# A change to a kernel

A Trainium2 kernel in raw Bass. Each change is traced through the code before it is run; then its result is given, and at the end why.

## The inputs

The reference program's inputs, by name, type and shape:

~~~text
x: float32 [625, 256]
src: int32 [20000]
dst: int32 [20000]
L0_gnn_W_l: float32 [256, 256]
L0_gnn_W_r: float32 [256, 256]
L0_gnn_b_r: float32 [256]
L0_mix_Wqkv: float32 [768, 256]
L0_mix_bqkv: float32 [768]
L0_mix_Wproj: float32 [256, 256]
L0_mix_bproj: float32 [256]
L0_mix_temperature: float32 [1, 8, 1, 1]
L0_ffn_W1: float32 [256, 1024]
L0_ffn_b1: float32 [1024]
L0_ffn_Wg: float32 [1024, 8]
L0_ffn_bg: float32 [8]
L0_ffn_Wd: float32 [8, 1024, 256]
L0_ffn_bd: float32 [8, 256]
~~~

## The kernel

This version passes the check below. Parts that the changes do not touch are left out, as marked.

~~~python
from contextlib import ExitStack
import concourse.bass as bass
from concourse import mybir
F32 = mybir.dt.float32
F16 = mybir.dt.float16
BF16 = mybir.dt.bfloat16
I32 = mybir.dt.int32
U32 = mybir.dt.uint32
ALU = mybir.AluOpType
ACT = mybir.ActivationFunctionType
AX = mybir.AxisListType
P = 128
LN_EPS = 1e-5
NORM_EPS = 1e-12
def gps_layer(nc, x, edges, w_qkv, b_qk, b_v, w_lr, b_r, w_proj, b_proj, temp,
              w1, b1, wg, bg, wd, bd, rows_sorted, out):
    N, C = out.shape
    TP = 125
    T = N // TP
    KC = C // P
    NCH = edges.shape[2]
    GC = 5
    NG = NCH // GC
    NP = NG // 2
    OHB = 7
    OHW = TP * (T - 1) + P
    H = temp.shape[1]
    D = C // H
    HG = P // D
    SC2 = float(D) ** 0.5
    SC = SC2 ** 0.5
    HID = w1.shape[2]
    KH = HID // P
    E = bg.shape[0]
    HALF = [(0, (N + 1) // 2), ((N + 1) // 2, N)]
    HW = HALF[0][1]
    BANK = 512
    SPLIT = [(0, BANK), (BANK, N)]
    EB = 4
    EVEN = 112
    assert EB <= T
    assert N == T * TP and NG * GC == NCH and H == 2 * HG
    with ExitStack() as ctx:
        def sb(name, shape, dt=F32):
            return ctx.enter_context(nc.sbuf_tensor(name, shape, dt))
        def sem(name):
            return ctx.enter_context(nc.semaphore(name))
        ps = ctx.enter_context(nc.psum_tensor("ps", [P, 8, BANK], F32))
        psf = ps[:, :, :].rearrange("p b n -> p (b n)")
        x_all = sb("x_all", [P, T, C])
        x_sb = x_all[0:TP]
        edges_sb = sb("edges_sb", [P, 2, NCH], I32)
        src_i, dst_i = edges_sb[0:TP, 0], edges_sb[0:TP, 1]
        wqkv_sb = sb("wqkv_sb", [P, KC, 3 * C])
# ... lines 55 to 68 left out
        WD = E * KH * C
        OH = OHB * 2 * GC * OHW // 2
        BIG = 2 * KH * N
# ... lines 72 to 79 left out
        ones_c = sb("ones_c", [P, P])
        sc2_col = sb("sc2_col", [P, 1])
        root = sb("root", [P, 1])
        base_col = sb("base_col", [P, 1])
        zeros = sb("zeros", [TP, BANK], BF16)
        thr = sb("thr", [TP, T + 1])
        erank = sb("erank", [TP, E])
        src_f = sb("src_f", [TP, NCH])
        dst_f = sb("dst_f", [TP, NCH])
        half_src = sb("half_src", [TP, NCH])
        tile_of = sb("tile_of", [1, T, NG])
        edge_tiles = sb("edge_tiles", [1, 2, T - 1, NG])
        between = sb("between", [1, T, NG])
        span = sb("span", [1, NG])
        two_code = sb("two_code", [1, NG])
        more_code = sb("more_code", [1, NG])
        ones_col = sb("ones_col", [TP, 1], BF16)
        pair_hi = sb("pair_hi", [1, NP])
        flags = sb("flags", [1, NP], I32)
        more = sb("more", [1, T, NG], I32)
        at_sb = sb("at_sb", [P, T * N])
        QB = P + 1
# ... lines 102 to 104 left out
        ge = at_sb[0:TP, 2 * T * C:2 * T * C + (T - 1) * NCH // 2].bitcast(BF16).rearrange("p (k g j) -> p k g j", k=T - 1, j=GC)
# ... lines 106 to 111 left out
        RW = C + rows_sorted.shape[1]
        row = sb("row", [TP, T, RW])
        RK = rows_sorted.shape[1]
# ... lines 115 to 119 left out
        bn = sb("bn", [TP, T, 6])
        mv = sb("mv", [TP, T, 2])
        rstd = sb("rstd", [TP, T])
        xn = x2n
        xnT = sb("xnT", [P, KC, N])
        xb = sb("xb", [TP, T, C])
        qk = qk_sb[0:TP, :].rearrange("p (t b c) -> p t b c", t=T, c=QB)
        sq = at_sb[0:TP, 0:T * 2 * C].rearrange("p (t c) -> p t c", t=T)
        vz = sb("vz", [TP, T, 2 * C])
        v = vz[:, :, 0:C]
        z = vz[:, :, C:2 * C]
        nrm = sb("nrm", [TP, T, 2, H])
        MA = sb("MA", [P, 2, P])
# ... lines 133 to 137 left out
        NGB = 4
# ... lines 139 to 142 left out
        PW = N + N % 2
# ... lines 144 to 146 left out
        A = at_sb[0:TP, :].rearrange("p (t n) -> p t n", t=T)
        AT = big[0:TP, 0:T * N].rearrange("p (s n) -> p s n", s=T)
# ... lines 149 to 166 left out
        STEPS = T + E - 1
# ... lines 168 to 177 left out
        in_wqkv = sem("in_wqkv")
# ... lines 179 to 188 left out
        ranks_ready = sem("ranks_ready")
        consts_ready = sem("consts_ready")
        node_ready = sem("node_ready")
        pool_chain = sem("pool_chain")
        dve_chain = sem("dve_chain")
        flag_rows = sem("flag_rows")
        flag_sum = sem("flag_sum")
        flags_ready = sem("flags_ready")
        oh_ready = sem("oh_ready")
        steps_ready = sem("steps_ready")
        wg_zero = sem("wg_zero")
        AT_ps = sem("AT_ps")
        AT_copied_a = sem("AT_copied_a")
# ... lines 202 to 215 left out
        var_ready = sem("var_ready")
        std_ready = sem("std_ready")
        xn_ready = sem("xn_ready")
# ... lines 219 to 225 left out
        half_ready = sem("half_ready")
        sums_ready = sem("sums_ready")
        xT_ps = sem("xT_ps")
        xT_copied = sem("xT_copied")
        qkv_ps = sem("qkv_ps")
        qk_ready = sem("qk_ready")
        vz_ready = sem("vz_ready")
        flag_read = sem("flag_read")
# ... lines 234 to 269 left out
        AW = TP + 1
        TW = (T - 1) * TP
        def a_last(t):
            return ps[:, 5 + t // 4, P * (t % 4):P * (t % 4) + AW]
        def sum_parts():
            for t in range(T):
                yield cum[:, t, 0:TW + 1], ps[0:TP, t, 0:TW + 1]
            yield cum[:, 0:4, TW + 1:N + 1], ps[0:TP, 5, :].rearrange("p (t n) -> p t n", n=P)[:, :, 1:AW]
            yield cum[:, 4, TW + 1:N + 1], ps[0:TP, 6, 1:AW]
        ACT_SUMS = (0, 2)
        def at_block(s, t):
            return ps[0:TP, s, TP * t:TP * (t + 1)] if t < 4 else ps[0:TP, 5 + s // 4, TP * (s % 4):TP * (s % 4 + 1)]
        def at_parts():
            for s in range(T):
                yield AT[:, s, 0:TW], ps[0:TP, s, 0:TW]
            yield AT[:, 0:4, TW:N], ps[0:TP, 5, 0:TW].rearrange("p (s n) -> p s n", n=TP)
            yield AT[:, 4, TW:N], ps[0:TP, 6, 0:TP]
        def act_steps(g):
            return 3
        QKV_BANKS = (7, 4, 5, 6)
        PAIR = 256
        JOB_M = 0
        JOB_QKT = JOB_M + 1
        JOB_U = JOB_QKT + T
        JOB_N = JOB_U + 4
        JOBS = JOB_N + 4
        FIRST = 4
        assert NG == 2 * NP and NG == FIRST + 2 * JOBS
        AHEAD = OHB + 1
        halves = [(hg, hf) for hg in range(2) for hf in range(2)]
        def groups_past(job):
            return [g for g in (AHEAD + 2 * job, AHEAD + 2 * job + 1) if g < NG]
        def x_bank(j):
            return ps[:, 4 + j, :]
        def x2T_bank(t):
            return ps[:, (4, 5, 6, 4, 5)[t], 0:KC * TP].rearrange("p (c n) -> p c n", c=KC)
        RP_BANKS = ((0, 7), (2, 1))
        ACT_AT = (0, 1, 2, 4)
        TOKENS = (range(0, 3), range(3, T))
        def columns(part):
            return TP * TOKENS[part][0], TP * (TOKENS[part][-1] + 1)
        def fa_bank(part, k):
            lo, hi = columns(part)
            return ps[:, (2, 1, 3, 0)[k % 4], 0:hi - lo]
        def lgT_bank(part):
            lo, hi = columns(part)
            return ps[:, 6 + part, 0:hi - lo]
        def lg_bank(part):
            return ps[0:TP, 4 + part, 0:E * len(TOKENS[part])]
        def f_at(k):
            return 2 * BANK * (k % 2)
        FIRST_PARTS = ((0, KH // 2), (KH // 2, KH - 1), (KH - 1, KH))
        units = [(hg, hf, m, pr) for hg in range(2) for hf in range(2) for m in range(T) for pr in range(2)]
        SLOTS = 3
        block = ctx.enter_context(nc.Block())
        @block.sync
        def _(sp):
            sp.dma_start(edges_sb[:, :, :], edges).then_inc(in_e, 16)
            sp.wait_ge(in_x, 16)
            sp.dma_start(wqkv_sb[:, :, :], w_qkv).then_inc(in_wqkv, 16)
            sp.dma_start(bqk_all[:, :], b_qk.partition_broadcast(P)).then_inc(in_bqk, 16)
            sp.dma_start(wlr_sb[:, :, :], w_lr).then_inc(in_wlr, 16)
            sp.dma_start(br_all[:, :], b_r.partition_broadcast(P)).then_inc(in_bias, 16)
            sp.dma_start(bproj_all[:, :], b_proj.partition_broadcast(P)).then_inc(in_bias, 16)
            sp.dma_start(temp_all[:, :], temp.partition_broadcast(P)).then_inc(in_bias, 16)
            sp.dma_start(bv_sb[:, :], b_v).then_inc(in_bv, 16)
            sp.dma_start(wproj_sb[:, :, :], w_proj).then_inc(in_wproj, 16)
            sp.dma_start(w1_sb[:, :, :], w1).then_inc(in_w1, 16)
            sp.dma_start(b1_sb[:, :], b1).then_inc(in_gate, 16)
            sp.wait_ge(wg_zero, 1)
            sp.dma_start(wg_sb[:, :, 0:E], wg).then_inc(in_gate, 16)
            sp.dma_start(bg_col[0:E, :], bg).then_inc(in_gate, 16)
            sp.wait_ge(A_ready, T + 1)
            for e in range(E):
                sp.dma_start(wd_sb[:, e, :, :], wd[:, e, :, :]).then_inc(in_wd, 16)
            sp.wait_ge(xs_ready, 1)
            sp.dma_start(bd_all, bd.partition_broadcast(TP)).then_inc(in_bd, 16)
            sp.wait_ge(rows_sent, 16 * T)
            by_row = rows_sorted.rearrange("(t p) c -> p t c", p=TP)
            sp.dma_start(kept[0:EVEN], by_row[0:EVEN]).then_inc(rows_back, 16)
            sp.dma_start(kept[EVEN:TP], by_row[EVEN:TP]).then_inc(rows_back, 16)
        @block.gpsimd
        def _(pool):
            made = [0]
            def step(ins):
                made[0] += 1
                ins.then_inc(pool_chain, 1)
                pool.wait_ge(pool_chain, made[0])
            nc.gpsimd.memset(zeros[:, :], 0.0).then_inc(zeros_ready, 1)
            nc.gpsimd.memset(ones_col[:, :], 1.0)
            step(nc.gpsimd.iota(node_ids[:, :], pattern=[[1, OHW]], base=0, channel_multiplier=0,
                                allow_small_or_imprecise_dtypes=True))
            step(nc.gpsimd.iota(ids_m1[:, :], pattern=[[1, OHW]], base=-1, channel_multiplier=0,
                                allow_small_or_imprecise_dtypes=True))
            nc.gpsimd.iota(thr[:, :], pattern=[[TP, T + 1]], base=0, channel_multiplier=0,
                           allow_small_or_imprecise_dtypes=True).then_inc(ids_ready, 1)
            step(nc.gpsimd.memset(ident[:, :], 0.0))
            nc.gpsimd.affine_select(out=ident[:, :], in_=ident[:, :], compare_op=ALU.not_equal, fill=1.0,
                                    base=0, pattern=[[-1, P]], channel_multiplier=1).then_inc(ident_ready, 1)
            step(nc.gpsimd.memset(ones_c[:, :], 1.0))
            nc.gpsimd.iota(erank[:, :], pattern=[[-1, E]], base=E, channel_multiplier=0,
                           allow_small_or_imprecise_dtypes=True).then_inc(ranks_ready, 1)
            step(nc.gpsimd.memset(base_col[:, :], 2.0 * N * SC2 * SC2))
            step(nc.gpsimd.memset(qk[:, :, 2:4, P:QB], 1.0))
# ... lines 374 to 387 left out
            step(nc.gpsimd.iota(tile_of[:, :, :], pattern=[[1, T], [0, NG]], base=0, channel_multiplier=0,
                                allow_small_or_imprecise_dtypes=True))
            pool.wait_ge(flag_read, 1)
            step(nc.gpsimd.tensor_tensor(edge_tiles[:, :, 0:2], edge_tiles[:, :, 0:2], edge_tiles[:, :, 2:4], ALU.add))
            step(nc.gpsimd.tensor_tensor(edge_tiles[:, :, 0], edge_tiles[:, :, 0], edge_tiles[:, :, 1], ALU.add))
            first, last = edge_tiles[:, 0, 0], edge_tiles[:, 1, 0]
            step(nc.gpsimd.tensor_tensor(span[:, :], last, first, ALU.subtract))
            step(nc.gpsimd.tensor_scalar(two_code[:, :], span[:, :], 0.0, 8.0, ALU.is_gt, ALU.mult))
            step(nc.gpsimd.tensor_scalar(more_code[:, :], span[:, :], 1.0, 128.0, ALU.is_gt, ALU.mult))
            step(nc.gpsimd.tensor_tensor(two_code[:, :], two_code[:, :], last, ALU.mult))
            step(nc.gpsimd.tensor_tensor(more_code[:, :], more_code[:, :], first, ALU.add))
            step(nc.gpsimd.tensor_tensor(two_code[:, :], two_code[:, :], more_code[:, :], ALU.add))
            step(nc.gpsimd.tensor_tensor(between[:, :, :], tile_of[:, :, :], first[:, None, :].broadcast_to([1, T, NG]),
                                         ALU.subtract))
            step(nc.gpsimd.tensor_tensor(tile_of[:, :, :], last[:, None, :].broadcast_to([1, T, NG]), tile_of[:, :, :],
                                         ALU.subtract))
            step(nc.gpsimd.tensor_scalar(between[:, :, :], between[:, :, :], 0.0, None, ALU.is_gt))
            step(nc.gpsimd.tensor_scalar(tile_of[:, :, :], tile_of[:, :, :], 0.0, None, ALU.is_gt))
            step(nc.gpsimd.tensor_tensor(tile_of[:, :, :], tile_of[:, :, :], between[:, :, :], ALU.mult))
            by_pair = two_code[:, :].rearrange("o (p w) -> o p w", w=2)
            step(nc.gpsimd.tensor_scalar(pair_hi[:, :], by_pair[:, :, 1], float(PAIR), None, ALU.mult))
            step(nc.gpsimd.tensor_tensor(pair_hi[:, :], pair_hi[:, :], by_pair[:, :, 0], ALU.add))
            nc.gpsimd.tensor_copy(flags[:, :], pair_hi[:, :])
            nc.gpsimd.tensor_copy(more[:, :, :], tile_of[:, :, :]).then_inc(flags_ready, 1)
            pool.wait_ge(A_done, 1)
            pool.wait_ge(vz_ready, T)
            step(nc.gpsimd.tensor_tensor(v_sum, v[:, 0, :], v[:, 1, :], ALU.add))
            for t in range(2, T - 1):
                step(nc.gpsimd.tensor_tensor(v_sum, v_sum, v[:, t, :], ALU.add))
# ... lines 417 to 422 left out
            nc.gpsimd.iota(node, pattern=[[TP, T]], base=0, channel_multiplier=1,
                           allow_small_or_imprecise_dtypes=True).then_inc(node_ready, 1)
            pool.wait_ge(node_ready, 1)
            pool.wait_ge(pos_ready, 1)
# ... lines 427 to 431 left out
                nc.gpsimd.indirect_dma_start(out, bass.IndirectOffsetOnAxis(node_u[:, t:t + 1], 0),
                                             x2[:, t, :], None).then_inc(out_sent, 16)
            pool.wait_ge(out_sent, 16 * T)
        @block.scalar
        def _(act):
            act.dma_start(x_all[:, :, :], x).then_inc(in_x, 16)
            act.wait_ge(root_ready, 1)
            nc.scalar.activation(root[:, :], root[:, :], ACT.Sqrt)
            def step_rows(g, first, last):
                for j in range(first, last):
                    ins = nc.scalar.activation(oh[:, g % OHB, 0, j, :], ids_m1[:, :], ACT.Sign,
                                               bias=half_src[:, g * GC + j:g * GC + j + 1])
                return ins
            def fill(g):
                if g >= OHB:
                    act.wait_ge(oh_free, g - OHB + 1)
                step_rows(g, 0, act_steps(g)).then_inc(steps_ready, 1)
            def fill_past(job):
                for g in groups_past(job):
                    fill(g)
            def square(t):
                act.wait_ge(qk_ready, t + 1)
                nc.scalar.activation(sq[:, t, :].rearrange("p (b c) -> p b c", b=4), qk[:, t, :, 0:P], ACT.Square
                                     ).then_inc(sq_ready, 1)
            act.wait_ge(ids_ready, 1)
            act.wait_ge(half_ready, 1)
            step_rows(0, 0, 2)
            act.wait_ge(var_ready, 1)
            nc.scalar.activation(rstd[:, :], rstd[:, :], ACT.Sqrt).then_inc(std_ready, 1)
            step_rows(0, 2, act_steps(0)).then_inc(steps_ready, 1)
            for j in range(3):
                own = slice(2 * TP * j, min(2 * TP * (j + 1), N))
                act.wait_ge(xT_ps, j + 1)
                nc.scalar.copy(xnT[:, :, own], x_bank(j)[:, 0:KC * (own.stop - own.start)].rearrange(
                    "p (c n) -> p c n", c=KC)).then_inc(xT_copied, 1)
            for t in range(T):
                fill(1 + t)
                square(t)
            for t in range(T):
                act.wait_ge(qkv_ps, T + t + 1)
                nc.scalar.copy(vz[:, t, 0:2 * C], ps[0:TP, QKV_BANKS[(T + t) % 4], :]).then_inc(vz_ready, 1)
                if t == 0:
                    act.wait_ge(sums_ready, 1)
                    nc.scalar.activation(nrm[:, :, 0, :], nrm[:, :, 0, :], ACT.Sqrt, scale=SC2)
                    nc.scalar.activation(nrm[:, :, 1, :], nrm[:, :, 1, :], ACT.Sqrt).then_inc(std_ready, 1)
            for g in range(T + 1, AHEAD):
                fill(g)
            fill_past(JOB_M)
            for j in range(T):
                act.wait_ge(b7_full, JOB_QKT + j + 1)
                nc.scalar.copy(qkT[:, 4 * TP * j:4 * TP * (j + 1)], ps[:, 7, 0:4 * TP]).then_inc(b7_free, 1)
                fill_past(JOB_QKT + j)
            for j in range(4):
                fill_past(JOB_U + j)
            act.wait_ge(consts_ready, 1)
            for j, (hg, hf) in enumerate(halves):
                lo, hi = HALF[hf]
                act.wait_ge(b7_full, JOB_N + j + 1)
                nc.scalar.activation(rn[:, hg, lo:hi], ps[:, 7, 0:hi - lo], ACT.Identity, bias=base_col[:, :]
                                     ).then_inc(b7_free, 1)
                fill_past(JOB_N + j)
            act.wait_ge(A_done, 1)
            for n, (sums, banks) in enumerate(sum_parts()):
                if n in ACT_SUMS:
                    nc.scalar.copy(sums, banks).then_inc(A_copied_a, 1)
            for u, (hg, hf, m, pr) in enumerate(units):
                lo, hi = HALF[hf]
                w = hi - lo
                act.wait_ge(s_ps, u + 1)
                if u >= NGB:
                    act.wait_ge(g_used, (u - NGB) // 2 + 1)
                b = 2 * (u % SLOTS)
                nc.scalar.activation(gsq[:, u % NGB, :, 0:w], ps[0:TP, b:b + 2, 0:w], ACT.Square,
                                     bias=sc2_col[0:TP, :]).then_inc(g_ready, 1)
            for n, (counts, blocks) in enumerate(at_parts()):
                if n in ACT_AT:
                    act.wait_ge(AT_ps, min(n + 1, T))
                    nc.scalar.copy(counts, blocks).then_inc(AT_copied_a, 1)
            def root_of(t):
                act.wait_ge(var2_ready, t + 1)
                nc.scalar.activation(rstd[:, t:t + 1], rstd[:, t:t + 1], ACT.Sqrt).then_inc(std2_ready, 1)
            def x2T_copy(t):
                act.wait_ge(x2T_ps, t + 1)
                nc.scalar.copy(x2nT[:, :, TP * t:TP * (t + 1)], x2T_bank(t)).then_inc(x2T_ready, 1)
            root_of(0)
            root_of(1)
# ... lines 518 to 521 left out
            nc.scalar.activation(root[:, :], root[:, :], ACT.Gelu)
            act.wait_ge(in_gate, 48)
            for part in range(2):
                lo, hi = columns(part)
                for k in range(KH):
                    act.wait_ge(fa_ps, KH * part + k + 1)
                    nc.scalar.activation(hT[:, k, lo:hi], fa_bank(part, k), ACT.Gelu, bias=b1_sb[:, k:k + 1]
                                         ).then_inc(ha_ready, 1)
                    if part == 0 and k == 1:
                        x2T_copy(T - 1)
            act.wait_ge(ex_in, 2)
            nc.scalar.activation(ex[:, :, :], lg[:, :, :], ACT.Exp).then_inc(ex_ready, 1)
            for c in range(KC):
                act.wait_ge(xsT_ps, c + 1)
                nc.scalar.copy(x2nT[:, c, :], psf[:, 1024 * c:1024 * c + N]).then_inc(xsT_ready, 1)
            for k in range(KH):
                act.wait_ge(f_ps, k + 1)
                nc.scalar.activation(hT[:, k, :], psf[:, f_at(k):f_at(k) + N], ACT.Gelu, bias=b1_sb[:, k:k + 1]
                                     ).then_inc(h_ready, 1)
            act.wait_ge(stair_ready, 1)
            act.wait_ge(h_ready, KH)
            for n in range(EB, STEPS):
                first = act.value_load(stair[0:1, 1, n:n + 1], max_val=(T - 1) * TP)
                act.wait_ge(e_ps, n - EB + 1)
                nc.scalar.copy(hT_step[:, n % EB, :, :], hT[:, :, bass.ds(first, TP)]).then_inc(hT_staged, 1)
        @block.vector
        def _(dve):
            made = [0]
            def step(ins):
                made[0] += 1
                ins.then_inc(dve_chain, 1)
                dve.wait_ge(dve_chain, made[0])
            nc.vector.memset(root[:, :], 1.0).then_inc(root_ready, 1)
            step(nc.vector.memset(sc2_col[:, :], SC2))
            step(nc.vector.memset(bg_col[:, :], 0.0))
            nc.vector.memset(wg_sb[:, :, :], 0.0).then_inc(wg_zero, 1)
            dve.wait_ge(in_e, 16)
            nc.vector.tensor_copy(src_f[:, :], src_i[:, :])
            step(nc.vector.tensor_copy(dst_f[:, :], dst_i[:, :]))
            nc.vector.tensor_scalar(half_src[:, :], src_f[:, :], -1.0, 0.5, ALU.mult, ALU.add).then_inc(half_ready, 1)
            dve.wait_ge(in_x, 16)
            for t in range(T):
                ins = nc.vector.bn_stats(bn[:, t, :], x_sb[:, t, :])
            step(ins)
            for t in range(T):
                ins = nc.vector.bn_aggr(mv[:, t, :], bn[:, t, :])
            step(ins)
            nc.vector.tensor_scalar(rstd[:, :], mv[:, :, 1], LN_EPS, None, ALU.add).then_inc(var_ready, 1)
            for k in range(1, T):
                ins = nc.vector.tensor_scalar(ge[:, k - 1].rearrange("p g j -> p (g j)"), dst_f[:, :], float(TP * k), None,
                                              ALU.is_ge)
            ins.then_inc(flag_rows, 1)
            dve.wait_ge(std_ready, 1)
            step(nc.vector.reciprocal(rstd[:, :], rstd[:, :]))
            for t in range(T):
                nc.vector.tensor_scalar(xn[:, t, :], x_sb[:, t, :], mv[:, t, 0:1], rstd[:, t:t + 1],
                                        ALU.subtract, ALU.mult).then_inc(xn_ready, 1)
            dve.wait_ge(ids_ready, 1)
            def fill(g):
                if g >= OHB:
                    dve.wait_ge(oh_free, g - OHB + 1)
                for j in range(GC):
                    col = g * GC + j
                    ins = nc.vector.tensor_scalar(oh[:, g % OHB, 1, j, :], node_ids[:, :], dst_f[:, col:col + 1], None,
                                                  ALU.is_equal)
                    if j >= act_steps(g):
                        ins = nc.vector.tensor_scalar(oh[:, g % OHB, 0, j, :], ids_m1[:, :], src_f[:, col:col + 1], 2.0,
                                                      ALU.is_ge, ALU.mult)
                ins.then_inc(oh_ready, 1)
            def fill_past(job):
                for g in groups_past(job):
                    fill(g)
            def biased(t):
                dve.wait_ge(qkv_ps, t + 1)
                nc.vector.tensor_tensor(qk[:, t, :, 0:P], ps[0:TP, QKV_BANKS[t % 4], :].rearrange("p (b c) -> p b c", b=4),
                                        bqk_sb[:, :].rearrange("p (b c) -> p b c", b=4), ALU.add).then_inc(qk_ready, 1)
            def head_sums(t):
                dve.wait_ge(sq_ready, t + 1)
                return nc.vector.tensor_reduce(nrm[:, t].rearrange("p w h -> p (w h)"),
                                               sq[:, t, :].rearrange("p (h d) -> p h d", d=D), AX.X, ALU.add)
            fill(0)
            dve.wait_ge(in_bqk, 16)
            biased(0)
            fill(1)
            biased(1)
            head_sums(0)
            biased(2)
            dve.wait_ge(flag_sum, 1)
            past_first = ps[0:1, 0, 0:(T - 1) * NG].rearrange("p (k g) -> p k g", k=T - 1)
            nc.vector.tensor_scalar(edge_tiles[:, 0], past_first, GC * TP - 0.5, None, ALU.is_gt)
            nc.vector.tensor_scalar(edge_tiles[:, 1], past_first, 0.5, None, ALU.is_gt).then_inc(flag_read, 1)
            fill(2)
            head_sums(1)
            biased(3)
            biased(4)
            head_sums(2)
            head_sums(3)
            head_sums(4).then_inc(sums_ready, 1)
            dve.wait_ge(std_ready, 2)
            step(nc.vector.tensor_scalar(nrm[:, :, :, :], nrm[:, :, :, :], NORM_EPS, None, ALU.max))
            step(nc.vector.reciprocal(nrm[:, :, :, :], nrm[:, :, :, :]))
            dve.wait_ge(in_bias, 48)
            nc.vector.scalar_tensor_tensor(nrm[:, :, 0, :], nrm[:, :, 0, :], SC2,
                                           temp_sb[:, None, :].broadcast_to([TP, T, H]), ALU.mult, ALU.mult)
            nc.vector.tensor_scalar(nrm[:, :, 1, :], nrm[:, :, 1, :], SC, None, ALU.mult).then_inc(norms_ready, 1)
            dve.wait_ge(norms_ready, 1)
            for t in range(T):
# ... lines 629 to 644 left out
            for j, (hg, hf) in enumerate(halves):
                lo, hi = HALF[hf]
                dve.wait_ge(b7_full, JOB_U + j + 1)
                nc.vector.scalar_tensor_tensor(uq[:, hg, lo:hi], ps[:, 7, 0:hi - lo], ks[:, hg:hg + 1],
                                               qT[:, hg, lo:hi], ALU.add, ALU.mult).then_inc(b7_free, 1)
                fill_past(JOB_U + j)
            for j in range(4):
# ... lines 652 to 664 left out
            step(nc.vector.tensor_scalar(cnt[:, :], cnt[:, :], 2.0, None, ALU.max))
            nc.vector.reciprocal(cnt[:, :], cnt[:, :]).then_inc(A_ready, 1)
            dve.wait_ge(v_sum_ps, 1)
            nc.vector.tensor_scalar(vs[:, :], ps[:, 7, C:C + 2], SC2 * SC2, None, ALU.mult).then_inc(v_sum_read, 1)
            dve.wait_ge(in_bv, 16)
            dve.wait_ge(v_sum_read, 1)
            for k in range(4):
                hg, (lo, hi) = k // 2, HALF[k % 2]
                dve.wait_ge(g_used, T * (k + 1))
                nc.vector.scalar_tensor_tensor(yT[:, hg, lo:hi], ps[:, 6 + k % 2, 0:hi - lo], vs[:, hg:hg + 1],
                                               rn[:, hg, lo:hi], ALU.add, ALU.mult).then_inc(y_left, 1)
                dve.wait_ge(y_left, k + 1)
                nc.vector.tensor_scalar(yT[:, hg, lo:hi], yT[:, hg, lo:hi], bv_sb[:, hg:hg + 1], None, ALU.add
# ... lines 678 to 772 left out
            for n in range(STEPS):
# ... lines 774 to 783 left out
                nc.vector.scalar_tensor_tensor(tile_x2, ps[0:TP, 4 + n % EB, 0:C], tile_prob, tile_x2,
                                               ALU.mult, ALU.add).then_inc(acc_ready, 1)
        @block.tensor
        def _(pe):
            mm = nc.tensor.matmul
            def zeroed(b):
                mm(ps[:, b, :], zeros[:, 0:P], zeros[:, :], start=True, stop=False, skip_group_check=True)
            pe.wait_ge(zeros_ready, 1)
            for n in range(18):
                zeroed(1 + n % 3)
            pe.wait_ge(ident_ready, 1)
            for j in range(3):
                first, last = 2 * j, min(2 * j + 2, T)
                pe.wait_ge(xn_ready, last)
                for c in range(KC):
                    for t in range(first, last):
                        at = TP * (c * (last - first) + t - first)
                        ins = nc.tensor.transpose(x_bank(j)[:, at:at + TP], xn[:, t, P * c:P * (c + 1)],
                                                  ident[0:TP, 0:TP])
                ins.then_inc(xT_ps, 1)
            def projected(n, t, parts):
                for lo, hi, w in parts:
                    for c in range(KC):
                        ins = mm(ps[0:TP, QKV_BANKS[n % 4], lo:hi], xnT[:, c, TP * t:TP * (t + 1)], w[:, c, :],
                                 start=(c == 0), stop=(c == KC - 1))
                ins.then_inc(qkv_ps, 1)
            pe.wait_ge(in_wqkv, 16)
            for t in range(T):
                pe.wait_ge(xT_copied, min(t // 2 + 1, 3))
                if 1 <= t < 4:
                    pe.wait_ge(xT_copied, t)
                if t == 4:
                    pe.wait_ge(qk_ready, 1)
                projected(t, t, [(0, 2 * C, wqkv_sb[:, :, 0:2 * C])])
                if t == 0:
                    pe.wait_ge(flag_rows, 1)
                    for j in range(GC):
                        ins = mm(ps[0:1, 0, 0:(T - 1) * NG], ones_col[:, :], ge[:, :, :, j], start=(j == 0), stop=(j == GC - 1))
                    ins.then_inc(flag_sum, 1)
            pe.wait_ge(in_wlr, 16)
            for t in range(T):
                if t < 4:
                    pe.wait_ge(qk_ready, t + 2)
                else:
                    pe.wait_ge(vz_ready, 1)
                projected(T + t, t, [(0, C, wqkv_sb[:, :, 2 * C:3 * C]), (C, 2 * C, wlr_sb[:, :, 0:C])])
            pe.wait_ge(flag_read, 1)
            zeroed(0)
            pe.wait_ge(vz_ready, T)
            for b in range(4, 7):
                zeroed(b)
            pe.wait_ge(flags_ready, 1)
            def products(g, tile):
                buf = g % OHB
                for j in range(GC):
                    node_of = oh[:, buf, 1, j, bass.ds(tile * TP, P)]
                    mm(psf[:, bass.ds(tile * BANK, TW + 1)], node_of, oh[:, buf, 0, j, 0:TW + 1],
                       start=False, stop=False, skip_group_check=True)
                    mm(psf[:, bass.ds(tile * P + 5 * BANK, AW)], node_of, oh[:, buf, 0, j, TW:N + 1],
                       start=False, stop=False, skip_group_check=True)
            def other_tiles(g, own):
                with pe.If(own > 7):
                    products(g, nc.s_assert_within((own >> 3) & 15, min_val=0, max_val=T - 1,
                                                   skip_runtime_bounds_check_because="a second tile is there"))
                    with pe.If(own > 127):
                        with pe.Fori(1, T) as t:
                            there = pe.value_load(more[0:1, bass.ds(t, 1), g], min_val=0, max_val=E)
                            with pe.If(there > 0):
                                products(g, t)
            codes = [pe.value_load(flags[0:1, p:p + 1], min_val=0, max_val=PAIR * PAIR - 1) for p in range(NP)]
            def pair(p):
                code = codes[p]
                for g, own in ((2 * p, code), (2 * p + 1, code >> 8)):
                    first = nc.s_assert_within(own & 7, min_val=0, max_val=T - 1,
                                               skip_runtime_bounds_check_because="each group has edges, each of a tile")
                    pe.wait_ge(oh_ready, g + 1)
                    pe.wait_ge(steps_ready, g + 1)
                    products(g, first)
                with pe.If((code & 0xF8F8) > 0):
                    other_tiles(2 * p, code & (PAIR - 1))
                    other_tiles(2 * p + 1, code >> 8)
                mm(ps[:, 6, 256:258], zeros[:, 0:P], zeros[:, 0:2], start=False, stop=False,
                   skip_group_check=True).then_inc(oh_free, 2)
            def sums():
                for hg in range(2):
                    for t in range(T):
                        ins = mm(ps[:, 7, QB * hg:QB * (hg + 1)], qk[:, t, 2 + hg, 0:P], qk[:, t, 2 + hg, :],
                           start=(t == 0), stop=(t == T - 1))
                ins.then_inc(b7_full, 1)
            def transposed_qk(j):
                for n in range(4 * j, 4 * j + 4):
                    part, t = n // T, n % T
                    ins = nc.tensor.transpose(ps[:, 7, TP * (n % 4):TP * (n % 4 + 1)],
                                              qk[:, t, part, 0:P], ident[0:TP, 0:TP])
                ins.then_inc(b7_full, 1)
            for n in range(FIRST // 2):
                pair(n)
            pe.wait_ge(qk_scaled, T)
            pe.wait_ge(consts_ready, 1)
            sums()
            pair(FIRST // 2 + JOB_M)
            for j in range(T):
                pe.wait_ge(b7_free, JOB_QKT + j)
                transposed_qk(j)
                pair(FIRST // 2 + JOB_QKT + j)
            for j, (hg, hf) in enumerate(halves):
                lo, hi = HALF[hf]
                pe.wait_ge(b7_free, JOB_U + j)
                mm(ps[:, 7, 0:hi - lo], MA[:, hg, :], qT[:, hg, lo:hi], start=True, stop=True).then_inc(b7_full, 1)
                pair(FIRST // 2 + JOB_U + j)
            for j, (hg, hf) in enumerate(halves):
                lo, hi = HALF[hf]
                pe.wait_ge(b7_free, JOB_N + j)
                mm(ps[:, 7, 0:hi - lo], blk[:, :], uq[:, hg, lo:hi], start=True, stop=True).then_inc(b7_full, 1)
                pair(FIRST // 2 + JOB_N + j)
            for b in range(7):
                ins = mm(ps[:, b, 0:2], zeros[:, 0:P], zeros[:, 0:2], start=False, stop=True, skip_group_check=True)
            ins.then_inc(A_done, 1)
            def kept_busy(n, b):
                for _ in range(n):
                    mm(ps[:, b, :], zeros[:, 0:P], zeros[:, :], start=True, stop=True)
# ... lines 905 to 963 left out
            def x2_transposed(t):
                pe.wait_ge(xn2_ready, t + 1)
                if t >= 3:
                    pe.wait_ge(x2T_ready, t - 2)
                for c in range(KC):
                    ins = nc.tensor.transpose(x2T_bank(t)[:, c], x2n[:, t, P * c:P * (c + 1)], ident[0:TP, 0:TP])
                ins.then_inc(x2T_ps, 1)
# ... lines 971 to 993 left out
            def gate(part, half):
                lo, hi = columns(part)
                pe.wait_ge(ha_ready, KH * part + 4 * (half + 1))
                for i in range(4):
                    k = 4 * half + i
                    ins = mm(ps[D * i:D * (i + 1), 6 + part, 0:hi - lo], wg_sb[:, k, :], hT[:, k, lo:hi],
                             start=(half == 0), stop=(half == 1), tile_position=(0, D * i),
                             skip_group_check=True)
                if half:
                    ins.then_inc(lgT_ps, 1)
            def logits(part):
                pe.wait_ge(lgT_copied, part + 1)
                for i, t in enumerate(TOKENS[part]):
                    ins = mm(lg_bank(part)[:, E * i:E * (i + 1)], lgT[:, TP * t:TP * (t + 1)], part_sum[:, :],
                             start=True, stop=True)
                ins.then_inc(lg_ps, 1)
# ... lines 1010 to 1086 left out
_OUT = (625, 256)
def kernel(**inputs):
# ... lines 1089 to 1092 left out
    def rows(w, k):
        return np.ascontiguousarray(w.reshape(k, 128, -1).transpose(1, 0, 2))
    def partitions(rows_of_tiles):
        return np.concatenate([rows_of_tiles, np.zeros((3,) + rows_of_tiles.shape[1:], rows_of_tiles.dtype)])
# ... lines 1097 to 1116 left out
    args = [nc.dram_tensor(f"in_{n}", v.shape, mybir.dt.from_np(v.dtype), kind="ExternalInput").ap()
            for n, v in arrays.items()]
    out = nc.dram_tensor("out_0", _OUT, F32, kind="ExternalOutput").ap()
    rows_sorted = nc.dram_tensor("rows_sorted", (625, 265), F32, kind="Internal").ap()
# ... lines 1121 to 1124 left out
~~~

## The check

Each version is built for the chip and then run in the instruction-level simulator with its race detector on. The run must end, and the outputs must be finite and agree with the reference within bounds. A version can fail by a data race, a semaphore race, a deadlock, NaN or inf, wrong values, a read of memory that it has not written, or a refusal by the build. The simulator fills memory that was never written with NaN and refuses most reads of bytes that still belong to an earlier tile. The race detector takes semaphore waits and drains, with what follows from them, as order. Queue order serves between TensorE's matmuls and transposes, except in the row-tile case below; on another engine it does not order a compute instruction's write after an earlier compute instruction's read, whatever the distance. It also counts as data races, when nothing orders them, two engines on one PSUM bank and 32-partition quadrant, reads included; two matmuls from different row tiles of one tiling mode into one bank and quadrant; and two Pool instructions in which different Q7 cores both read or both write the same 16 partitions, the cores being counted from each operand's start partition. A wait on an engine's compute instruction covers its earlier compute instructions. Most reads of SBUF or PSUM bytes last written under another tensor's name are refused, padding included.

## Change 1, to the kernel above

~~~diff
--- before.py
+++ after.py
@@ -83,6 +83,7 @@
         base_col = sb("base_col", [P, 1])
         zeros = sb("zeros", [TP, BANK], BF16)
         thr = sb("thr", [TP, T + 1])
+        below = sb("below", [TP, T - 1])
         erank = sb("erank", [TP, E])
         src_f = sb("src_f", [TP, NCH])
         dst_f = sb("dst_f", [TP, NCH])
@@ -192,6 +193,8 @@
         pool_chain = sem("pool_chain")
         dve_chain = sem("dve_chain")
         flag_rows = sem("flag_rows")
+        codes_ready = sem("codes_ready")
+        dst_ready = sem("dst_ready")
         flag_sum = sem("flag_sum")
         flags_ready = sem("flags_ready")
         oh_ready = sem("oh_ready")
@@ -286,7 +289,7 @@
             yield AT[:, 4, TW:N], ps[0:TP, 6, 0:TP]
         def act_steps(g):
             return 3
-        QKV_BANKS = (7, 4, 5, 6)
+        QKV_BANKS = (7, 4, 5, 6, 0, 4, 5, 6, 0, 7)
         PAIR = 256
         JOB_M = 0
         JOB_QKT = JOB_M + 1
@@ -321,12 +324,12 @@
         FIRST_PARTS = ((0, KH // 2), (KH // 2, KH - 1), (KH - 1, KH))
         units = [(hg, hf, m, pr) for hg in range(2) for hf in range(2) for m in range(T) for pr in range(2)]
         SLOTS = 3
+        LN_PARTS = ((0, 2), (2, T))
         block = ctx.enter_context(nc.Block())
         @block.sync
         def _(sp):
             sp.dma_start(edges_sb[:, :, :], edges).then_inc(in_e, 16)
             sp.wait_ge(in_x, 16)
-            sp.dma_start(wqkv_sb[:, :, :], w_qkv).then_inc(in_wqkv, 16)
             sp.dma_start(bqk_all[:, :], b_qk.partition_broadcast(P)).then_inc(in_bqk, 16)
             sp.dma_start(wlr_sb[:, :, :], w_lr).then_inc(in_wlr, 16)
             sp.dma_start(br_all[:, :], b_r.partition_broadcast(P)).then_inc(in_bias, 16)
@@ -361,6 +364,8 @@
                                 allow_small_or_imprecise_dtypes=True))
             step(nc.gpsimd.iota(ids_m1[:, :], pattern=[[1, OHW]], base=-1, channel_multiplier=0,
                                 allow_small_or_imprecise_dtypes=True))
+            nc.gpsimd.iota(below[:, :], pattern=[[-2 * TP, T - 1]], base=1 - 2 * TP, channel_multiplier=0,
+                           allow_small_or_imprecise_dtypes=True)
             nc.gpsimd.iota(thr[:, :], pattern=[[TP, T + 1]], base=0, channel_multiplier=0,
                            allow_small_or_imprecise_dtypes=True).then_inc(ids_ready, 1)
             step(nc.gpsimd.memset(ident[:, :], 0.0))
@@ -397,6 +402,10 @@
             step(nc.gpsimd.tensor_tensor(two_code[:, :], two_code[:, :], last, ALU.mult))
             step(nc.gpsimd.tensor_tensor(more_code[:, :], more_code[:, :], first, ALU.add))
             step(nc.gpsimd.tensor_tensor(two_code[:, :], two_code[:, :], more_code[:, :], ALU.add))
+            by_pair = two_code[:, :].rearrange("o (p w) -> o p w", w=2)
+            step(nc.gpsimd.tensor_scalar(pair_hi[:, :], by_pair[:, :, 1], float(PAIR), None, ALU.mult))
+            step(nc.gpsimd.tensor_tensor(pair_hi[:, :], pair_hi[:, :], by_pair[:, :, 0], ALU.add))
+            nc.gpsimd.tensor_copy(flags[:, :], pair_hi[:, :]).then_inc(codes_ready, 1)
             step(nc.gpsimd.tensor_tensor(between[:, :, :], tile_of[:, :, :], first[:, None, :].broadcast_to([1, T, NG]),
                                          ALU.subtract))
             step(nc.gpsimd.tensor_tensor(tile_of[:, :, :], last[:, None, :].broadcast_to([1, T, NG]), tile_of[:, :, :],
@@ -404,10 +413,6 @@
             step(nc.gpsimd.tensor_scalar(between[:, :, :], between[:, :, :], 0.0, None, ALU.is_gt))
             step(nc.gpsimd.tensor_scalar(tile_of[:, :, :], tile_of[:, :, :], 0.0, None, ALU.is_gt))
             step(nc.gpsimd.tensor_tensor(tile_of[:, :, :], tile_of[:, :, :], between[:, :, :], ALU.mult))
-            by_pair = two_code[:, :].rearrange("o (p w) -> o p w", w=2)
-            step(nc.gpsimd.tensor_scalar(pair_hi[:, :], by_pair[:, :, 1], float(PAIR), None, ALU.mult))
-            step(nc.gpsimd.tensor_tensor(pair_hi[:, :], pair_hi[:, :], by_pair[:, :, 0], ALU.add))
-            nc.gpsimd.tensor_copy(flags[:, :], pair_hi[:, :])
             nc.gpsimd.tensor_copy(more[:, :, :], tile_of[:, :, :]).then_inc(flags_ready, 1)
             pool.wait_ge(A_done, 1)
             pool.wait_ge(vz_ready, T)
@@ -435,6 +440,7 @@
         @block.scalar
         def _(act):
             act.dma_start(x_all[:, :, :], x).then_inc(in_x, 16)
+            act.dma_start(wqkv_sb[:, :, :], w_qkv).then_inc(in_wqkv, 16)
             act.wait_ge(root_ready, 1)
             nc.scalar.activation(root[:, :], root[:, :], ACT.Sqrt)
             def step_rows(g, first, last):
@@ -454,27 +460,51 @@
                 nc.scalar.activation(sq[:, t, :].rearrange("p (b c) -> p b c", b=4), qk[:, t, :, 0:P], ACT.Square
                                      ).then_inc(sq_ready, 1)
             act.wait_ge(ids_ready, 1)
-            act.wait_ge(half_ready, 1)
-            step_rows(0, 0, 2)
-            act.wait_ge(var_ready, 1)
-            nc.scalar.activation(rstd[:, :], rstd[:, :], ACT.Sqrt).then_inc(std_ready, 1)
-            step_rows(0, 2, act_steps(0)).then_inc(steps_ready, 1)
-            for j in range(3):
+            act.wait_ge(dst_ready, 1)
+            for k in range(1, T):
+                ins = nc.scalar.activation(ge[:, k - 1].rearrange("p g j -> p (g j)"), dst_f[:, :], ACT.Sign,
+                                           bias=below[:, k - 1:k], scale=2.0)
+            ins.then_inc(flag_rows, 1)
+            def xT_copy(j):
                 own = slice(2 * TP * j, min(2 * TP * (j + 1), N))
                 act.wait_ge(xT_ps, j + 1)
                 nc.scalar.copy(xnT[:, :, own], x_bank(j)[:, 0:KC * (own.stop - own.start)].rearrange(
                     "p (c n) -> p c n", c=KC)).then_inc(xT_copied, 1)
-            for t in range(T):
-                fill(1 + t)
-                square(t)
-            for t in range(T):
+            def root_part(n):
+                act.wait_ge(var_ready, n + 1)
+                lo, hi = LN_PARTS[n]
+                nc.scalar.activation(rstd[:, lo:hi], rstd[:, lo:hi], ACT.Sqrt).then_inc(std_ready, 1)
+            root_part(0)
+            act.wait_ge(half_ready, 1)
+            step_rows(0, 0, 2)
+            xT_copy(0)
+            root_part(1)
+            step_rows(0, 2, act_steps(0)).then_inc(steps_ready, 1)
+            fill(1)
+            xT_copy(1)
+            square(0)
+            xT_copy(2)
+            def vz_copy(t):
                 act.wait_ge(qkv_ps, T + t + 1)
-                nc.scalar.copy(vz[:, t, 0:2 * C], ps[0:TP, QKV_BANKS[(T + t) % 4], :]).then_inc(vz_ready, 1)
-                if t == 0:
-                    act.wait_ge(sums_ready, 1)
-                    nc.scalar.activation(nrm[:, :, 0, :], nrm[:, :, 0, :], ACT.Sqrt, scale=SC2)
-                    nc.scalar.activation(nrm[:, :, 1, :], nrm[:, :, 1, :], ACT.Sqrt).then_inc(std_ready, 1)
-            for g in range(T + 1, AHEAD):
+                nc.scalar.copy(vz[:, t, 0:2 * C], ps[0:TP, QKV_BANKS[T + t], :]).then_inc(vz_ready, 1)
+            square(1)
+            fill(2)
+            square(2)
+            square(3)
+            step_rows(3, 0, 1)
+            square(4)
+            vz_copy(0)
+            act.wait_ge(sums_ready, 1)
+            nc.scalar.activation(nrm[:, :, 0, :], nrm[:, :, 0, :], ACT.Sqrt, scale=SC2)
+            nc.scalar.activation(nrm[:, :, 1, :], nrm[:, :, 1, :], ACT.Sqrt).then_inc(std_ready, 1)
+            step_rows(3, 1, act_steps(3)).then_inc(steps_ready, 1)
+            vz_copy(1)
+            vz_copy(2)
+            fill(4)
+            vz_copy(3)
+            fill(5)
+            vz_copy(4)
+            for g in range(6, AHEAD):
                 fill(g)
             fill_past(JOB_M)
             for j in range(T):
@@ -557,25 +587,35 @@
             nc.vector.memset(wg_sb[:, :, :], 0.0).then_inc(wg_zero, 1)
             dve.wait_ge(in_e, 16)
             nc.vector.tensor_copy(src_f[:, :], src_i[:, :])
-            step(nc.vector.tensor_copy(dst_f[:, :], dst_i[:, :]))
+            nc.vector.tensor_copy(dst_f[:, :], dst_i[:, :]).then_inc(dst_ready, 1)
+            dve.wait_ge(dst_ready, 1)
             nc.vector.tensor_scalar(half_src[:, :], src_f[:, :], -1.0, 0.5, ALU.mult, ALU.add).then_inc(half_ready, 1)
+            def variances(lo, hi):
+                for t in range(lo, hi):
+                    ins = nc.vector.bn_aggr(mv[:, t, :], bn[:, t, :])
+                step(ins)
+                nc.vector.tensor_scalar(rstd[:, lo:hi], mv[:, lo:hi, 1], LN_EPS, None, ALU.add).then_inc(var_ready, 1)
+            def normalised(n):
+                lo, hi = LN_PARTS[n]
+                dve.wait_ge(std_ready, n + 1)
+                step(nc.vector.reciprocal(rstd[:, lo:hi], rstd[:, lo:hi]))
+                for t in range(lo, hi):
+                    nc.vector.tensor_scalar(xn[:, t, :], x_sb[:, t, :], mv[:, t, 0:1], rstd[:, t:t + 1],
+                                            ALU.subtract, ALU.mult).then_inc(xn_ready, 1)
             dve.wait_ge(in_x, 16)
-            for t in range(T):
-                ins = nc.vector.bn_stats(bn[:, t, :], x_sb[:, t, :])
-            step(ins)
-            for t in range(T):
-                ins = nc.vector.bn_aggr(mv[:, t, :], bn[:, t, :])
-            step(ins)
-            nc.vector.tensor_scalar(rstd[:, :], mv[:, :, 1], LN_EPS, None, ALU.add).then_inc(var_ready, 1)
-            for k in range(1, T):
-                ins = nc.vector.tensor_scalar(ge[:, k - 1].rearrange("p g j -> p (g j)"), dst_f[:, :], float(TP * k), None,
-                                              ALU.is_ge)
-            ins.then_inc(flag_rows, 1)
-            dve.wait_ge(std_ready, 1)
-            step(nc.vector.reciprocal(rstd[:, :], rstd[:, :]))
-            for t in range(T):
-                nc.vector.tensor_scalar(xn[:, t, :], x_sb[:, t, :], mv[:, t, 0:1], rstd[:, t:t + 1],
-                                        ALU.subtract, ALU.mult).then_inc(xn_ready, 1)
+            nc.vector.bn_stats(bn[:, 0, :], x_sb[:, 0, :])
+            step(nc.vector.bn_stats(bn[:, 1, :], x_sb[:, 1, :]))
+            variances(0, 2)
+            nc.vector.bn_stats(bn[:, 2, :], x_sb[:, 2, :])
+            normalised(0)
+            nc.vector.bn_stats(bn[:, 3, :], x_sb[:, 3, :])
+            step(nc.vector.bn_stats(bn[:, 4, :], x_sb[:, 4, :]))
+            variances(2, T)
+            dve.wait_ge(flag_sum, 1)
+            past_first = ps[0:1, 0, 0:(T - 1) * NG].rearrange("p (k g) -> p k g", k=T - 1)
+            nc.vector.tensor_scalar(edge_tiles[:, 0], past_first, GC * TP - 1.0, None, ALU.is_gt)
+            nc.vector.tensor_scalar(edge_tiles[:, 1], past_first, 1.0 - GC * TP, None, ALU.is_gt).then_inc(flag_read, 1)
+            normalised(1)
             dve.wait_ge(ids_ready, 1)
             def fill(g):
                 if g >= OHB:
@@ -593,7 +633,7 @@
                     fill(g)
             def biased(t):
                 dve.wait_ge(qkv_ps, t + 1)
-                nc.vector.tensor_tensor(qk[:, t, :, 0:P], ps[0:TP, QKV_BANKS[t % 4], :].rearrange("p (b c) -> p b c", b=4),
+                nc.vector.tensor_tensor(qk[:, t, :, 0:P], ps[0:TP, QKV_BANKS[t], :].rearrange("p (b c) -> p b c", b=4),
                                         bqk_sb[:, :].rearrange("p (b c) -> p b c", b=4), ALU.add).then_inc(qk_ready, 1)
             def head_sums(t):
                 dve.wait_ge(sq_ready, t + 1)
@@ -602,22 +642,18 @@
             fill(0)
             dve.wait_ge(in_bqk, 16)
             biased(0)
-            fill(1)
             biased(1)
             head_sums(0)
+            fill(1)
             biased(2)
-            dve.wait_ge(flag_sum, 1)
-            past_first = ps[0:1, 0, 0:(T - 1) * NG].rearrange("p (k g) -> p k g", k=T - 1)
-            nc.vector.tensor_scalar(edge_tiles[:, 0], past_first, GC * TP - 0.5, None, ALU.is_gt)
-            nc.vector.tensor_scalar(edge_tiles[:, 1], past_first, 0.5, None, ALU.is_gt).then_inc(flag_read, 1)
-            fill(2)
             head_sums(1)
             biased(3)
+            head_sums(2)
             biased(4)
-            head_sums(2)
             head_sums(3)
             head_sums(4).then_inc(sums_ready, 1)
-            dve.wait_ge(std_ready, 2)
+            fill(2)
+            dve.wait_ge(std_ready, 3)
             step(nc.vector.tensor_scalar(nrm[:, :, :, :], nrm[:, :, :, :], NORM_EPS, None, ALU.max))
             step(nc.vector.reciprocal(nrm[:, :, :, :], nrm[:, :, :, :]))
             dve.wait_ge(in_bias, 48)
@@ -789,10 +825,16 @@
             def zeroed(b):
                 mm(ps[:, b, :], zeros[:, 0:P], zeros[:, :], start=True, stop=False, skip_group_check=True)
             pe.wait_ge(zeros_ready, 1)
-            for n in range(18):
+            for n in range(15):
+                zeroed(1 + n % 3)
+            pe.wait_ge(flag_rows, 1)
+            for j in range(GC):
+                ins = mm(ps[0:1, 0, 0:(T - 1) * NG], ones_col[:, :], ge[:, :, :, j], start=(j == 0), stop=(j == GC - 1))
+            ins.then_inc(flag_sum, 1)
+            for n in range(3):
                 zeroed(1 + n % 3)
             pe.wait_ge(ident_ready, 1)
-            for j in range(3):
+            def x_transposed(j):
                 first, last = 2 * j, min(2 * j + 2, T)
                 pe.wait_ge(xn_ready, last)
                 for c in range(KC):
@@ -801,10 +843,11 @@
                         ins = nc.tensor.transpose(x_bank(j)[:, at:at + TP], xn[:, t, P * c:P * (c + 1)],
                                                   ident[0:TP, 0:TP])
                 ins.then_inc(xT_ps, 1)
+            x_transposed(0)
             def projected(n, t, parts):
                 for lo, hi, w in parts:
                     for c in range(KC):
-                        ins = mm(ps[0:TP, QKV_BANKS[n % 4], lo:hi], xnT[:, c, TP * t:TP * (t + 1)], w[:, c, :],
+                        ins = mm(ps[0:TP, QKV_BANKS[n], lo:hi], xnT[:, c, TP * t:TP * (t + 1)], w[:, c, :],
                                  start=(c == 0), stop=(c == KC - 1))
                 ins.then_inc(qkv_ps, 1)
             pe.wait_ge(in_wqkv, 16)
@@ -813,25 +856,25 @@
                 if 1 <= t < 4:
                     pe.wait_ge(xT_copied, t)
                 if t == 4:
-                    pe.wait_ge(qk_ready, 1)
+                    pe.wait_ge(flag_read, 1)
                 projected(t, t, [(0, 2 * C, wqkv_sb[:, :, 0:2 * C])])
-                if t == 0:
-                    pe.wait_ge(flag_rows, 1)
-                    for j in range(GC):
-                        ins = mm(ps[0:1, 0, 0:(T - 1) * NG], ones_col[:, :], ge[:, :, :, j], start=(j == 0), stop=(j == GC - 1))
-                    ins.then_inc(flag_sum, 1)
+                if t < 2:
+                    x_transposed(t + 1)
+            def code_of(p):
+                return pe.value_load(flags[0:1, p:p + 1], min_val=0, max_val=PAIR * PAIR - 1)
             pe.wait_ge(in_wlr, 16)
+            pe.wait_ge(codes_ready, 1)
+            codes = [code_of(0)]
             for t in range(T):
-                if t < 4:
-                    pe.wait_ge(qk_ready, t + 2)
-                else:
-                    pe.wait_ge(vz_ready, 1)
+                pe.wait_ge(qk_ready, (2, 3, 4, 5, 5)[t])
                 projected(T + t, t, [(0, C, wqkv_sb[:, :, 2 * C:3 * C]), (C, 2 * C, wlr_sb[:, :, 0:C])])
-            pe.wait_ge(flag_read, 1)
+                for p in range(1 + 3 * t, 4 + 3 * t):
+                    codes.append(code_of(p))
+            pe.wait_ge(vz_ready, 3)
+            for b in (4, 5, 6):
+                zeroed(b)
+            pe.wait_ge(vz_ready, 4)
             zeroed(0)
-            pe.wait_ge(vz_ready, T)
-            for b in range(4, 7):
-                zeroed(b)
             pe.wait_ge(flags_ready, 1)
             def products(g, tile):
                 buf = g % OHB
@@ -850,7 +893,6 @@
                             there = pe.value_load(more[0:1, bass.ds(t, 1), g], min_val=0, max_val=E)
                             with pe.If(there > 0):
                                 products(g, t)
-            codes = [pe.value_load(flags[0:1, p:p + 1], min_val=0, max_val=PAIR * PAIR - 1) for p in range(NP)]
             def pair(p):
                 code = codes[p]
                 for g, own in ((2 * p, code), (2 * p + 1, code >> 8)):
~~~

### Trace

**Step 1. Hunks in order.**
- `below` [125, T-1] is new in SBUF; semaphores `codes_ready` and `dst_ready` are new.
- `QKV_BANKS` becomes ten entries (7,4,5,6,0,4,5,6,0,7), indexed by n without `% 4`.
- `LN_PARTS` = (0,2),(2,5) is new. The `w_qkv` DMA moves from the sync queue to scalar.
- Pool: an iota fills `below`; the `pair_hi`/`flags` work moves earlier and increments `codes_ready`.
- Scalar: writes `ge` with Sign; `root_part`, `xT_copy`, `square`, `vz_copy` and the fills are interleaved.
- Vector: `dst_ready`, `variances`, `normalised`; `edge_tiles` thresholds change; `std_ready` target 2 becomes 3.
- Tensor: the flag matmuls move before the transposes; `x_transposed(1)` and `(2)` follow projections 0 and 1; `codes` are loaded among projections 5 to 9; the waits before `zeroed` change from `flag_read, 1` (bank 0) and `vz_ready, T` (banks 4 to 6) to `vz_ready` 4 and 3.

**Step 2. New tile `below`.** The iota gives 1-250-250(k-1) = 1-250k for column k-1. It precedes the `thr` iota, whose `ids_ready` increment covers it. Scalar waits `ids_ready, 1` before using it as a [125,1] bias. The bytes are written before the read, and `below` itself is 16 bytes per partition.

**Step 3. Do the flags keep their meaning?** Sign(2·dst + 1 - 250k) has an odd argument, so it is never 0: +1 when dst ≥ 125k, else -1. Both are exact in BF16. A group sums 5·125 = 625 entries. All past gives 625 > 624; one missing gives 623, false. None past gives -625, not > -624; one past gives -623, true. The values match the former tests.

**Step 4. Who orders `ge`?** Scalar waits `dst_ready, 1`, posted by the `dst_f` copy. Its fourth Sign increments `flag_rows`, and tensor waits for it before reading. `ge` starts at 2·T·C in `at_sb`, where `sq` ends, so the squares do not touch it. Closed.

**Step 5. Layer norm.** Stats 0 and 1 are covered by the step on stat 1. `variances(0,2)` steps its aggregates and posts `var_ready` 1; scalar root 0 posts `std_ready` 1; `normalised(0)` waits 1 and steps its reciprocal. Stats 2 and 3 are covered by the step on stat 4. `variances(2,5)` writes `rstd[:,2:5]`, disjoint from columns 0:2. Root 1 posts 2, the norm square roots post 3, and the vector wait is 3. `half_src` reads `src_f`, covered by the `dst_ready` wait on the later copy.

**Step 6. Does the new interleaving lock up?** Flag sums need only `dst_ready` and `ids_ready`. `x_transposed(0)` needs `xn_ready` 2, which needs root 0. Scalar then copies transpose 0 and does root 1; vector passes `flag_sum` and normalises 2 to 4. Tensor does projection 0, transpose 1 (`xn_ready` 4), projection 1, transpose 2 (`xn_ready` 5). Scalar's `square(0)` needs `qk_ready` 1 from projection 0, so transpose copy 2 is reached. Projections 2 and 3 need copies 2 and 3, and projection 4 needs `flag_read`. Squares 0 to 4 alternate with `biased` and `head_sums` without a cycle: `biased(4)` needs `head_sums(2)` first, whose square needs only `qk_ready` 3. `sums_ready` needs no `vz_copy`. No deadlock appears.

**Step 7. Pool codes.** `pair_hi` steps before `flags` is copied; `codes_ready` follows. Tensor waits for it before `code_of(0)`. JOBS = 1+5+4+4 = 14, NG = 4+28 = 32, NP = 16. The loads are 1 + 5·3 = 16, indices 0 to 15. `more` still has `flags_ready`. Closed.

**Step 8. PSUM banks through the projections.**
- n=0: bank 7. n=1,2,3: banks 4,5,6, after `xT_copied` 1,2,3.
- n=4: bank 0, after `flag_read`, which covers both vector reads of the flag sums.
- n=5: bank 4, last read by `biased(1)`, wait 2. n=6: bank 5, wait 3. n=7: bank 6, wait 4.
- n=8: bank 0, read by `biased(4)`, wait 5. n=9: bank 7, read by `biased(0)`, wait 5.

Every write here has its predecessor's read ordered.

**Step 9. Who frees the banks afterwards?** `vz_copy(0..2)` reads banks 4,5,6, and `pe.wait_ge(vz_ready, 3)` precedes their zeroing. `vz_copy(3)` reads bank 0, and `vz_ready, 4` precedes `zeroed(0)`. `vz_copy(4)` reads `QKV_BANKS[9]` = bank 7 and posts `vz_ready` 5. The next tensor write to bank 7 is `sums()`: `mm(ps[:, 7, QB * hg:QB * (hg + 1)], ...)` with start on t=0. Formerly n=9 was bank 4, n=8 was bank 7, and `vz_ready, T` covered both. That wait is gone.

**Step 10. Does another wait imply `vz_ready` 5 before `sums()`?** Tensor waits `flags_ready, 1`: pool work resting on `flag_read`, while pool's `vz_ready, T` stands after `A_done`. Pairs 0 and 1 are groups 0 to 3 and need `steps_ready` up to 4. Scalar's fourth increment is on `step_rows(3, 1, ...)`, before `vz_copy(1)`. Even `fill(5)` comes before `vz_copy(4)`; only `fill(6)`, value 7, follows it, and tensor asks for 7 in `pair(3)`, after `sums()`. `oh_ready` 4 comes from vector fills that need no `oh_free` below group 7. `consts_ready` is posted on partly left-out lines.

**Step 11. `qk_scaled, T`.** Its increments are left out (vector, after `norms_ready`). The printed chain into them rests on `std_ready` 3, which scalar posts after `vz_copy(0)` only. Nothing printed makes vector wait for `vz_ready` 5. A hidden wait cannot be excluded, but the scaling of `qk` has no evident use of `vz`.

**Step 12. Is the overlap a conflict?** `vz_copy(4)` reads partitions 0:125 of bank 7; `sums()` writes all 128 partitions, columns 0:258. Same bank and quadrants, tensor write against scalar read: the Trainium skill's PSUM page calls this a collision and a hazard for the data read. Tensor queue order orders projection 9 before `sums()`, not scalar's read before it.

**Step 13. Remaining.** The `w_qkv` DMA keeps its own semaphore at 16. The moved `fill` calls keep group order on each engine, so `steps_ready` and `oh_ready` counts still match the groups.

**Step 14. Weighing.** One fault stands: the scalar read of bank 7 in `vz_copy(4)` has no ordering before `sums()` rewrites that bank. Every other handoff closed, with values and waits intact. The forecast is a data race on PSUM bank 7, with doubt left only by the unprinted vector and pool lines.

Verdict before the run: it fails with a data race (chance of passing: 14 in 100).

### Result

The version failed with a data race.

~~~text
PsumBankConflict: PSUM bank conflict (core 0): PE WRITE(ps) and the earlier Activation READ(ps) both use PSUM bank 7, partitions 0-31, and nothing orders them: the earlier instruction is Activation instruction #42 and engine PE is only synchronized with Activation instructions through #38.
Prior Instruction I-271 : ACT TensorCopy wait:S[qkv_ps]>=10 out=[dt.float32@vz_set+2048:[[2560, 125], [1, 512]]] in=[dt.float32@ps_set+3584:[[4096, 125], [1, 512]]]  update:S[vz_ready]++1
Current Instruction I-3055 :  PE Matmult wait:S[consts_ready]>=1 out=[dt.float32@ps_set+3584:[[4096, 128], [1, 129]]] in=[dt.float32@qk_sb_set+258:[[2580, 125], [1, 129]], dt.float32@qk_sb_set+258:[[2580, 125], [1, 128]]] start_tensor_calc=True stop_tensor_calc=False tile_size=(128, 128) tile_position=(0, 0) 
~~~

## Trying a fix

Step 9 found this fault. Activation #42 is `vz_copy(4)`, the read of bank 7 (`qkv_ps` 10); the PE write is the first matmul of `sums()`. PE reaches only #38, `vz_copy(3)`, through `vz_ready` 4. `sums()` needs `vz_ready` at T.

~~~diff
--- before.py
+++ after.py
@@ -923,4 +923,5 @@
             pe.wait_ge(qk_scaled, T)
             pe.wait_ge(consts_ready, 1)
+            pe.wait_ge(vz_ready, T)
             sums()
             pair(FIRST // 2 + JOB_M)
~~~

The fifth `vz_ready` increment is on `vz_copy(4)` itself, so the read of bank 7 ends before `sums()` writes. No cycle arises: that copy needs projection 9 and follows `fill(5)`, which waits for no `oh_free`, and tensor has issued all projections by then. The early zeroing of banks 4, 5, 6 and 0 is kept. Bank 7 was the only printed handoff left open; a second fault hidden in left-out lines is the remaining risk. Chance of passing: 90 in 100.

The patched version passed the check.

The run confirms that the added `pe.wait_ge(vz_ready, T)` orders `vz_copy(4)` before `sums()` and that no deadlock follows; the patched version was not run on a chip. It cures the fault and gives up the overlap of that copy with `sums()`, while banks 4, 5, 6 and 0 are still zeroed at the smaller counts. The change's other hunks passed together in this version and were not tested alone.

## Why change 1 failed

The rule comes from the message and the Trainium skill's PSUM page: two engines on one bank and 32-partition quadrant need an order. Before the change, `pe.wait_ge(vz_ready, T)` before `zeroed(4)` gave it for all the copies. On a chip no wait would hold `sums()` back for the copy either: overtaking it, `sums()` could overwrite the last tile's `v` and the first two columns of its `z` before they are read, or meet the read in a `PSUM_COLLISION`. Whether timing would bring the two together is not run.

The trace in hindsight. Step 9 decided it, and step 10 rightly found no printed wait that closes the gap. One slip in step 10: "only `fill(6)`, value 7, follows it". `AHEAD` is 8, so `fill(7)`, value 8, and later fills follow `vz_copy(4)` too; the conclusion stands, since `pair(3)` comes after `sums()`. Steps 10 and 11 left open whether unprinted lines behind `consts_ready` and `qk_scaled` imply the fifth copy; the message shows that they do not.

To carry over. When a change reassigns PSUM banks or lowers the count of a wait, list the last readers of each bank and check that the next writer on another engine is ordered after each of them, by a wait for that read's own count or by any other chain of waits that covers it.
